# A change to a kernel

A Trainium2 kernel in raw Bass. Each change is traced through the code before it is run; then its result is given, and at the end why.

## The inputs

The reference program's inputs, by name, type and shape:

~~~text
x: float32 [8, 256, 128]
ctx_1024: float32 [8, 256, 128]
mask_BxS_ik0: int32 [8, 256]
mask_Bx1x1xS2_ff0: float32 [8, 1, 1, 256]
L0_ffn_W1: float32 [512, 128]
L0_ffn_b1: float32 [512]
L0_ffn_W2: float32 [128, 512]
L0_ffn_b2: float32 [128]
L1_xattn_Wq: float32 [128, 1024]
L1_xattn_Wkv: float32 [128, 2048]
L1_xattn_Wout: float32 [1024, 128]
L1_xattn_bout: float32 [128]
L1_ffn_bn_gamma: float32 [128]
L1_ffn_bn_beta: float32 [128]
L1_ffn_w_q: float32 [2048, 128]
L1_ffn_keys_p: float32 [8, 32, 2, 128]
L1_ffn_down: float32 [8192, 128]
L1_ffn_up: float32 [8192, 128]
L2_xattn_Wq: float32 [128, 128]
L2_xattn_bq: float32 [128]
L2_xattn_Wk: float32 [128, 128]
L2_xattn_bk: float32 [128]
L2_xattn_Wv: float32 [128, 128]
L2_xattn_bv: float32 [128]
L2_xattn_Wo: float32 [128, 128]
L2_xattn_bo: float32 [128]
L2_ffn_w_red: float32 [128, 16]
L2_ffn_wg: float32 [8, 16]
L2_ffn_W1: float32 [8, 128, 256]
L2_ffn_b1: float32 [8, 256]
L2_ffn_W2: float32 [8, 256, 128]
L2_ffn_b2: float32 [8, 128]
L3_xattn_Wq: float32 [128, 1024]
L3_xattn_Wk: float32 [128, 1024]
L3_xattn_Wv: float32 [128, 1024]
L3_xattn_Wo: float32 [1024, 128]
L3_ffn_gate_w: float32 [8, 128]
L3_ffn_we_gate: float32 [8, 128, 128]
L3_ffn_we_up: float32 [8, 128, 128]
L3_ffn_we_down: float32 [8, 128, 128]
L3_ffn_ws_gate: float32 [256, 128]
L3_ffn_ws_up: float32 [256, 128]
L3_ffn_ws_down: float32 [128, 256]
~~~

## The kernel

This version passes the check below. Parts that the changes do not touch are left out, as marked.

~~~python
from contextlib import ExitStack
import concourse.bass as bass
from concourse import mybir
from concourse.alu_op_type import AluOpType as ALU
ACT = mybir.ActivationFunctionType
AX = mybir.AxisListType.X
F32 = mybir.dt.float32
BF16 = mybir.dt.bfloat16
I32 = mybir.dt.int32
U32 = mybir.dt.uint32
P = 128
D = 128
BATCH, SEQ = 8, 256
TOKENS = BATCH * SEQ
TILES = TOKENS // P
TPB = SEQ // P
HEADS = 16
PAIRS = HEADS // 2
STEPS = PAIRS // 2
# ... lines 20 to 26 left out
NEWTON = 3
# ... lines 28 to 30 left out
def take_counts(layer, c):
    layer.ctx, layer.xn, layer.ln, layer.stat, layer.stages = c["ctx"], c["xn"], c["ln"], c["stat"], c["stages"]
class Wide:
    def __init__(self, kind, base, number):
        self.kind, self.wide, self.number = kind, True, number
        take_counts(self, base)
        self.pairs = number * BATCH * PAIRS
        self.batches, self.values = number * BATCH, number * BATCH * 4
        self.after = dict(base, ctx=base["ctx"] + BATCH, xn=base["xn"] + TPB * BATCH, ln=base["ln"] + BATCH,
                          stat=base["stat"] + 7 * BATCH, stages=base["stages"] + 1)
class Narrow:
    def __init__(self, kind, base, number):
        self.kind, self.wide, self.number = kind, False, number
        take_counts(self, base)
        self.after = dict(base, ctx=base["ctx"] + (BATCH if kind == "raw" else 0), xn=base["xn"] + TPB * BATCH, ln=base["ln"] + BATCH,
# ... lines 46 to 50 left out
def known_below(g, n):
    return isinstance(g, int) and g < n
def build(nc, w, out, layers):
    with ExitStack() as ctx:
# ... lines 55 to 58 left out
        x = sb("x", [P, TILES, D])
        xn_all = sb("xn_all", [P, TILES, D])
# ... lines 61 to 77 left out
        xn = sb("xn", [P, TPB, D])
        xnT = sb("xnT", [P, SEQ])
        QT = sb("QT", [P, PAIRS, SEQ])
        KM = sb("KM", [P, PAIRS, 2, SEQ])
        VP = sb("VP", [P, TPB, HEADS, P])
        both = sb("both", [P, 4096])
        OT = sb("OT", [P, PAIRS, SEQ])
# ... lines 85 to 88 left out
        QA, OTN = OT[:, 0:4, :], OT[:, 4:8, :].rearrange("p a b -> p (a b)")
# ... lines 90 to 112 left out
        WO1 = W1ALL[:, 3072:4096].rearrange("p (j d) -> p j d", j=PAIRS)
# ... lines 114 to 116 left out
        WO3 = sb("WO3", [P, PAIRS, D])
        WQ2, WK2, WV2, WO2 = (sb(n, [P, D]) for n in ("WQ2", "WK2", "WV2", "WO2"))
        bq2, bk2 = (sb(n, [P, 1]) for n in ("bq2", "bk2"))
        bo1, bo2, bq2row = (sb(n, [P, D]) for n in ("bo1", "bo2", "bq2row"))
        bv2 = sb("bv2", [P, D])
        psum = ctx.enter_context(nc.psum_tensor("bank", [P, 8 * GROUP], F32))
        bank = [psum[:, i * GROUP:(i + 1) * GROUP] for i in range(8)]
# ... lines 124 to 150 left out
        w_pt = [sem("w_pt0"), sem("w_pt1")]
        w_av, w_ot = sem("w_av"), sem("w_ot")
        w_qk, w_qk_out, w_v, w_v_out = sem("w_qk"), sem("w_qk_out"), sem("w_v"), sem("w_v_out")
        w_ln, w_ln_out, w_out, w_added = sem("w_ln"), sem("w_ln_out"), sem("w_out"), sem("w_added")
# ... lines 155 to 157 left out
        def seed(dve, variance, lo, hi, at):
            dve.tensor_scalar(veps[:, lo:hi], variance, EPS, None, ALU.add).then_inc(stat_step, 1)
            dve.tensor_scalar(vhalf[:, lo:hi], variance, EPS, -0.5, ALU.add, ALU.mult).then_inc(stat_step, 1)
# ... lines 161 to 164 left out
            dve.tensor_scalar(rstd[:, lo:hi].bitcast(I32), vbits[:, lo:hi], -1.0, RSQRT_SEED,
                              ALU.mult, ALU.add).then_inc(seed_ready, 1)
        S = dict(
            x=x, xn_all=xn_all, xnT_all=xnT_all, ident=ident, identB=identB, bank=bank, psum=psum, outT=outT, QT=QT, OT=OT,
# ... lines 169 to 172 left out
        zero = {k: 0 for k in ("ctx", "xn", "ln", "stat", "stages")}
# ... lines 174 to 184 left out
        for A in plan:
# ... lines 186 to 196 left out
        def _(sp):
# ... lines 198 to 214 left out
            for A in layers_attn:
                more = A is not layers_attn[-1]
# ... lines 217 to 229 left out
                if more:
                    sp.wait_ge(ctx_ready, A.ctx + BATCH)
                    sp.dma_start(ctxT_in[:], ctxT_v[:, 0:SEQ]).then_inc(ctx_in, 16)
                if A is layers_attn[0]:
                    for kind, pairs in layer_weights:
                        if kind.startswith("ffn"):
                            ffn.loads(sp, kind)
                        for dst, name in pairs:
                            src = w["bq2" if name == "bq2row" else name]
                            if name in ("bo1", "bo2", "bq2row"):
                                src = src.rearrange("p o -> o p").broadcast_to([P, D])
                            sp.dma_start(dst[:], src).then_inc(w_in[layer_of[kind]], 16)
            for kind, pairs in layer_weights:
                sp.wait_ge(w_in[layer_of[kind]], 16 * (len(pairs) or ffn.n_loads(kind)))
# ... lines 244 to 259 left out
        def own_queries(m, i):
            flat = XA[:, m % 2, i].rearrange("p s d -> p (s d)")
            return bass.AP(tensor=flat.tensor, offset=flat.offset, ap=[list(flat.ap[0]), [32, 4], [D + 8, 4], [1, 8]])
# ... lines 263 to 267 left out
        def narrow_tensor(pe, A):
            WQ, WK, WV, WO = weights.get(A.kind, (None,) * 4)
# ... lines 270 to 304 left out
            def out_product(b, where):
                for i in range(TPB):
                    last = pe.matmul(where[:, i * D:(i + 1) * D], XO[:, SEQ + i * P:SEQ + (i + 1) * P], WO[:],
                                     start=True, stop=True)
                last.then_inc(n_out, 1)
# ... lines 310 to 418 left out
            for b in narrow_steps():
# ... lines 420 to 438 left out
                if biased_kind and m < BATCH:
                    queries_by_token(m)
                    if m >= 3:
                        pe.wait_ge(n_ot, 2 * A.g(b) + 1)
                        out_product(m - 3, bank[0])
            if biased_kind:
                for back in range(BATCH - 3, BATCH):
# ... lines 446 to 454 left out
                    out_product(back, home)
# ... lines 456 to 539 left out
        def narrow_vector(dve, A, following):
            biased_kind = A.kind == "bias"
            def normalise(m):
                dve.wait_ge(newton_step, LN_CHAIN * (A.ln + m + 1))
                if m >= 1:
                    dve.wait_ge(n_ln, A.lns(m - 1))
                    if not biased_kind:
                        dve.wait_ge(n_xa, A.g(m - 1) + 1)
                for i in range(TPB):
                    dve.tensor_scalar(xn[:, i, :], x[:, TPB * m + i, :], mv[:, i, 0:1], rstd[:, i:i + 1],
                                      ALU.subtract, ALU.mult).then_inc(xn_ready, 1)
# ... lines 551 to 553 left out
            def queries(m):
# ... lines 555 to 557 left out
                for i in range(TPB):
                    last = dve.tensor_tensor(own_queries(m, i),
                                             bank[2][:, SEQ + i * P:SEQ + (i + 1) * P].rearrange(
                                                 "p (r s c) -> p r s c", r=4, s=4),
                                             bq2row[:].rearrange("p (r s c) -> p r s c", r=4, s=4), ALU.add)
                last.then_inc(n_xa, 1)
            def add_out(b, where):
                dve.wait_ge(n_out, b + 1)
                dve.wait_ge(n_biased, b + 1)
                xb = x[:, TPB * b:TPB * b + TPB, :]
                dve.tensor_tensor(xb, where[:, 0:SEQ].rearrange("p (i d) -> p i d", i=TPB), xb, ALU.add)\
# ... lines 569 to 577 left out
            def reduce_half(n, k, r, src):
                i = 1 if k < 2 else 0
                flat = XA[:, n % 2, i].rearrange("p s d -> p (s d)")
                if k < 2:
                    first, dims = 2 * k * D + (0 if k else 16) + 32 * r, [[32, 2], [D, 2]]
                    src = src.rearrange("p (r s n) -> p r s n", r=2, s=2)
                else:
                    first, dims = 16 + 32 * r, [[32, 2], [2 * D - 16, 2], [D, 2]]
# ... lines 586 to 601 left out
            if not A.stages:
# ... lines 603 to 605 left out
                dve.tensor_reduce(slabmask[:], headmask[:].rearrange("p (r s) -> p s r", s=4), AX, ALU.add)\
                   .then_inc(n_masks, 1)
                dve.tensor_reduce(oneat[:], ident[:].rearrange("p (r c) -> p c r", c=32)[:, 0:32:16, :], AX, ALU.add)\
                   .then_inc(n_masks, 1)
                dve.wait_ge(n_masks, 2)
                dve.tensor_scalar(notat[:], oneat[:], -1.0, 1.0, ALU.mult, ALU.add).then_inc(n_masks, 1)
            normalise(0)
# ... lines 613 to 617 left out
            for b in narrow_steps():
# ... lines 619 to 629 left out
                if m < BATCH:
                    normalise(m)
# ... lines 632 to 655 left out
        def narrow_pool(pool, A):
            biased_kind = A.kind == "bias"
            def key_forms(m):
# ... lines 659 to 665 left out
                for s in range(4):
                    last = pool.tensor_scalar(KMS[:, s, :], src, slabmask[:, s:s + 1], zero1[:],
                                              ALU.mult, ALU.add)
# ... lines 669 to 671 left out
                for half_ in range(2):
                    at = 1 - half_
                    last = pool.tensor_scalar(KV[:, m % 2, half_, :], src, notat[:, at:at + 1], oneat[:, at:at + 1],
                                              ALU.mult, ALU.add)
# ... lines 676 to 683 left out
            def own_values(m):
# ... lines 685 to 688 left out
                if m >= 2:
                    pool.wait_ge(n_av, 2 * A.g(m - 2) + 2)
                for kt in range(TPB):
                    to = VPN[:, m % 2, kt, :, :, 0:8].rearrange("p s r c -> p r s c")
                    if biased_kind:
                        last = pool.tensor_tensor(to, values_all[:, TPB * m + kt, :].rearrange(
                            "p (r s c) -> p r s c", r=4, s=4),
                            bv2[:].rearrange("p (r s c) -> p r s c", r=4, s=4), ALU.add)
                    else:
                        last = pool.tensor_copy(to, ctxN[:, kt, :].rearrange("p (r s c) -> p r s c", r=4, s=4))
                last.then_inc(n_vp, 1)
            def bias_residual(m):
                pool.wait_ge(xn_ready, A.xn + TPB * m + TPB)
                xb = x[:, TPB * m:TPB * m + TPB, :]
                pool.tensor_tensor(xb, xb, bo2[:].unsqueeze(1).broadcast_to([P, TPB, D]), ALU.add).then_inc(n_biased, 1)
            def add_heads(b):
                pool.wait_ge(n_fin, 2 * A.g(b) + 2)
                xb = x[:, TPB * b:TPB * b + TPB, :]
                pool.tensor_tensor(xb, xb, heads_all[:, TPB * b:TPB * b + TPB, :], ALU.add).then_inc(n_added0, 1)
            if not A.stages:
                pool.memset(c15[:], 1.5).then_inc(zeros_done, 1)
                pool.memset(zero1[:], 0.0).then_inc(zeros_done, 1)
                pool.wait_ge(zeros_done, 2)
                clear(pool, A)
            rsqrt(pool, 0, TPB, A.ln)
            if not A.stages:
                pool.wait_ge(n_masks, 3)
            if biased_kind:
                pool.wait_ge(w_in[layer_of[A.kind]], 16 * 9)
                key_forms(0)
                bias_residual(0)
            else:
                key_forms(0)
                own_parts(0)
            own_values(0)
            for b in narrow_steps():
                m = b + 2
                if m < BATCH:
                    rsqrt(pool, 0, TPB, A.ln + m)
                    if not biased_kind:
                        own_parts(m)
                    else:
                        bias_residual(m)
                    key_forms(m)
                    own_values(m)
                if b >= 0 and not biased_kind:
                    add_heads(b)
        def clear(pool, A):
            pool.memset(VP[:], 0.0).then_inc(zeros_done, 1)
            pool.wait_ge(zeros_done, A.zeros - 1)
            pool.memset(VPN[:].rearrange("p b t s r c -> p (b t s r) c")[:, :, 8:9], 1.0).then_inc(zeros_done, 1)
        def wide_parts(eng, step):
            for u in range(STEPS):
                step("first", 0, u)
            with eng.Fori(1, BATCH - 1) as b:
                for u in range(STEPS):
                    step("loop", b, u)
            for u in range(STEPS):
                step("last", BATCH - 1, u)
        def steps_back(b, u, n):
            return (b, u - n) if u >= n else (b - 1, u - n + STEPS)
        def wide_scores(t):
            return psum[:, (t % 2) * 2 * GROUP:(t % 2 + 1) * 2 * GROUP].rearrange("p (h i k) -> p h i k", h=2, i=TPB)
        def wide_tensor(pe, A):
            WQ, WK, WV, WO = weights[A.kind]
            def pair(b, t):
                return A.pairs + PAIRS * b + t
            def heads(b, u):
                return A.pairs // 2 + STEPS * b + u
            def norm(b):
                pe.wait_ge(xn_ready, A.xn + TPB * b + TPB)
                if not known_below(b, 1):
                    pe.wait_ge(w_v_out, A.values + 4 * b)
                for i in range(TPB):
                    last = pe.transpose(bank[6][:, i * P:(i + 1) * P], xn[:, i, :], ident[:])
                last.then_inc(w_ln, 1)
            def queries_keys(b, j):
                g = pair(b, j)
                if not known_below(g, 1):
                    pe.wait_ge(w_qk_out, g)
# ... lines 769 to 774 stand in the diff
            def values(b, v, heads_so_far):
                half_, kt = v // 2, v % 2
                if heads_so_far is not None:
                    pe.wait_ge(w_ot, heads_so_far)
                elif v == 0:
                    pe.wait_ge(w_ln_out, A.batches + b + 1)
                else:
# ... lines 782 to 793 stand in the diff
                g = pair(b, t)
                pe.wait_ge(w_qk_out, g + 1)
                if not known_below(g, 2):
                    pe.wait_ge(w_neg, 4 * g - 4)
                s = wide_scores(t)
                for i in range(TPB):
                    for h in range(2):
                        rows = slice(64 * h, 64 * h + 64)
                        last = pe.matmul(s[:, h, i, :], QK[rows, t, 0, i * P:(i + 1) * P], QK[rows, t, 1, :],
                                         start=True, stop=True)
                last.then_inc(w_scores, 1)
            def transposes(b, t):
                g = pair(b, t)
                for i in range(TPB):
# ... lines 808 to 815 stand in the diff
                            last = pe.transpose(bank[4 + i][:, n * P:(n + 1) * P],
                                                PRW[:, t % 4, h, i, kt * P:(kt + 1) * P], ident[:])
                    last.then_inc(w_turned, 1)
            def weighted(b, u):
                for i in range(TPB):
                    pe.wait_ge(w_pt[i], pair(b, 2 * u + 2))
                if not known_below(heads(b, u), 1):
                    pe.wait_ge(w_ot, heads(b, u))
                if u == 0:
                    pe.wait_ge(w_v_out, A.values + 4 * b + 3)
                else:
                    pe.wait_ge(w_v_out, A.values + 4 * b + 4)
                if not (isinstance(b, int) and b == BATCH - 1):
                    if u == 1:
                        pe.wait_ge(w_ln_out, A.batches + b + 2)
                    elif u >= 2:
                        pe.wait_ge(w_v_out, A.values + 4 * b + 3 + u)
                for t in (2 * u, 2 * u + 1):
                    for kt in range(TPB):
                        for h in range(2):
                            rows = slice(64 * h, 64 * h + 64)
                            last = pe.matmul(bank[6][rows, (t % 2) * SEQ:(t % 2 + 1) * SEQ],
                                             VW[:, kt, (2 * t + h) * 64:(2 * t + h + 1) * 64],
                                             PTW[:, t % 2, h, kt, :], start=kt == 0, stop=kt == TPB - 1)
                    last.then_inc(w_av, 1)
            def step(part, b, u):
                more, behind = part != "last", part != "first"
                for t in (2 * u, 2 * u + 1):
                    scores(b, t)
                if behind or u >= 2:
                    weighted(*steps_back(b, u, 2))
                heads_so_far = heads(b, u - 1) if behind or u >= 2 else None
                if u < 3:
                    queries_keys(b, 2 * u + 2)
                elif more:
                    queries_keys(b + 1, 0)
                if behind or u >= 1:
                    bt, ut = steps_back(b, u, 1)
                    transposes(bt, 2 * ut)
                if u < 3:
                    values(b, u + 1, heads_so_far)
                elif more:
                    values(b + 1, 0, heads_so_far)
                if u < 3:
                    queries_keys(b, 2 * u + 3)
                elif more:
                    queries_keys(b + 1, 1)
                if behind or u >= 1:
                    transposes(bt, 2 * ut + 1)
# ... lines 865 to 871 stand in the diff
            norm(0)
            queries_keys(0, 0)
            values(0, 0, None)
            queries_keys(0, 1)
            wide_parts(pe, step)
            last_b = BATCH - 1
            weighted(last_b, 2)
            transposes(last_b, 6)
            transposes(last_b, 7)
            weighted(last_b, 3)
            out_product(last_b, PAIRS * BATCH)
        def wide_scalar(act, A):
            def pair(b, t):
                return A.pairs + PAIRS * b + t
            def heads(b, u):
                return A.pairs // 2 + STEPS * b + u
            def queries_keys(b, j):
                act.wait_ge(w_qk, pair(b, j) + 1)
                act.activation(QK[:, j, :, :], bank[7][:].rearrange("p (a n) -> p a n", a=2), ACT.Copy)\
                   .then_inc(w_qk_out, 1)
            def exps(b, t, tiles):
                g = pair(b, t)
                for i in tiles:
                    for h in range(2):
                        act.wait_ge(w_neg, 4 * g + 2 * i + h + 1)
                        p = PRW[:, t % 4, h, i, :]
                        last = act.activation(p, p, ACT.Exp, scale=-1.0, bias=wneg[:, t % 4, h, i:i + 1],
                                              accum_out=wsum[:, t % 4, h, i:i + 1])
                if tiles[-1] == TPB - 1:
                    last.then_inc(w_exp, 1)
            def copy_pt(b, t):
                g = pair(b, t)
                if not known_below(g, 2):
                    act.wait_ge(w_av, g - 1)
                act.wait_ge(w_turned, 2 * g + 2)
                act.activation(PTW[:, t % 2, :, :, P:2 * P], bank[5][:].rearrange("p (h i q) -> p h i q", h=2, i=TPB),
                               ACT.Copy).then_inc(w_pt[1], 1)
            def heads_out(b, u):
                act.wait_ge(w_av, pair(b, 2 * u + 2))
                if u == 0 and not known_below(b, 1):
                    act.wait_ge(w_out, A.batches + b)
                act.activation(OT[:, 2 * u:2 * u + 2, :], bank[6][:].rearrange("p (t q) -> p t q", t=2), ACT.Copy)\
                   .then_inc(w_ot, 1)
            def step(part, b, u):
                more, behind = part != "last", part != "first"
                exps(b, 2 * u, (0, 1))
                exps(b, 2 * u + 1, (0,))
                if behind or u >= 2:
                    heads_out(*steps_back(b, u, 2))
                exps(b, 2 * u + 1, (1,))
                if behind or u >= 1:
                    bt, ut = steps_back(b, u, 1)
                    copy_pt(bt, 2 * ut)
                if u < 3:
                    queries_keys(b, 2 * u + 3)
                elif more:
                    queries_keys(b + 1, 1)
                if behind or u >= 1:
                    copy_pt(bt, 2 * ut + 1)
            act.wait_ge(stage_done, A.stages)
            queries_keys(0, 1)
            wide_parts(act, step)
            last_b = BATCH - 1
            heads_out(last_b, 2)
            copy_pt(last_b, 6)
            copy_pt(last_b, 7)
            heads_out(last_b, 3)
        def wide_vector(dve, A, following):
            def pair(b, t):
                return A.pairs + PAIRS * b + t
            def penalty(b):
                if A.kind == "rows":
                    dve.tensor_copy(pen[:, 0:TPB], rowpen[:, bass.ds(TPB * b, TPB)]).then_inc(w_pen, 1)
                else:
                    dve.tensor_copy(pen[:], keymask[:, bass.ds(b * SEQ, SEQ)]).then_inc(w_pen, 1)
            def normalise(b):
                dve.wait_ge(newton_step, LN_CHAIN * (A.ln + b + 1))
                for i in range(TPB):
                    dve.tensor_scalar(xn[:, i, :], x[:, TPB * b + i, :], mv[:, i, 0:1], rstd[:, i:i + 1],
                                      ALU.subtract, ALU.mult).then_inc(xn_ready, 1)
            def norm_out(b):
                dve.wait_ge(w_ln, A.batches + b + 1)
                if not known_below(b, 1):
                    dve.wait_ge(w_qk, A.pairs + PAIRS * b)
                dve.tensor_copy(xnT[:], bank[6][:, 0:SEQ]).then_inc(w_ln_out, 1)
            def queries_keys(b, j):
                dve.wait_ge(w_qk, pair(b, j) + 1)
                dve.tensor_copy(QK[:, j, :, :], bank[7][:].rearrange("p (a n) -> p a n", a=2)).then_inc(w_qk_out, 1)
            def values(b, v):
                half_, kt = v // 2, v % 2
                dve.wait_ge(w_v, A.values + 4 * b + v + 1)
                if not known_below(b, 1):
                    dve.wait_ge(w_av, A.pairs + PAIRS * (b - 1) + (4 if half_ == 0 else PAIRS))
                dve.tensor_copy(VW[:, kt, half_ * GROUP:(half_ + 1) * GROUP], bank[6][:]).then_inc(w_v_out, 1)
            def add_out(b):
                dve.wait_ge(w_out, A.batches + b + 1)
# ... lines 968 to 974 stand in the diff
                s = wide_scores(t)
                dve.wait_ge(w_pen, A.batches + b + 1)
                dve.wait_ge(w_scores, g + 1)
                if not known_below(g, 4):
                    dve.wait_ge(w_turned, 2 * (g - 3))
                if not known_below(g, 1):
                    dve.wait_ge(w_turn, g)
                dve.memset(scratch[:, 1:2], 0.0).then_inc(w_turn, 1)
                for i in range(TPB):
                    mask = pen[:, i:i + 1].broadcast_to([P, SEQ]) if A.kind == "rows" else pen[:]
                    for h in range(2):
                        dve.tensor_tensor_reduce(PRW[:, t % 4, h, i, :], s[:, h, i, :], mask, -1.0, BIG, ALU.add,
                                                 ALU.min, wneg[:, t % 4, h, i:i + 1]).then_inc(w_neg, 1)
            def inverses(b, t):
                g = pair(b, t)
                dve.wait_ge(w_exp, g + 1)
                dve.reciprocal(winv[:, t % 4], wsum[:, t % 4]).then_inc(w_inv, 1)
            def copy_pt(b, t):
                g = pair(b, t)
                if not known_below(g, 2):
                    dve.wait_ge(w_av, g - 1)
                dve.wait_ge(w_turned, 2 * g + 1)
                dve.tensor_copy(PTW[:, t % 2, :, :, 0:P], bank[4][:].rearrange("p (h i q) -> p h i q", h=2, i=TPB))\
                   .then_inc(w_pt[0], 1)
            def step(part, b, u):
                more, behind = part != "last", part != "first"
                maxima(b, 2 * u)
                maxima(b, 2 * u + 1)
                inverses(b, 2 * u)
                if u < 3:
                    queries_keys(b, 2 * u + 2)
                elif more:
# ... lines 1007 to 1026 stand in the diff
                if u == 1 and behind:
                    add_out(b - 1)
            normalise(0)
            if A.kind == "rows":
                dve.wait_ge(rowmask_in, 16)
                dve.tensor_scalar(rowpen[:], rowmask[:], -1.0, PENALTY, ALU.add, ALU.mult).then_inc(rowpen_ready, 1)
                dve.wait_ge(rowpen_ready, 1)
                dve.wait_ge(w_in[layer_of[A.kind]], 16 * WIDE_LOADS[A.kind])
            else:
                dve.wait_ge(keymask_in, 16)
            penalty(0)
            norm_out(0)
            queries_keys(0, 0)
            values(0, 0)
            wide_parts(dve, step)
            last_b = BATCH - 1
            copy_pt(last_b, 6)
            copy_pt(last_b, 7)
            if following:
                ffn.early_stats(dve, following)
            add_out(last_b)
            dve.wait_ge(w_added, A.batches + BATCH)
            dve.nop().then_inc(stage_done, 1)
        def wide_pool(pool, A):
            def step(part, b, u):
                for t in (2 * u, 2 * u + 1):
                    pool.wait_ge(w_inv, A.pairs + PAIRS * b + t + 1)
                    for i in range(TPB):
                        p = PRW[:, t % 4, :, i, :]
# ... lines 1056 to 1064 stand in the diff
                    pool.tensor_tensor(xb, xb, bo1[:].unsqueeze(1).broadcast_to([P, TPB, D]), ALU.add)\
                        .then_inc(biased, 1)
            rsqrt(pool, 0, TPB, A.ln)
            if A.kind == "rows":
                pool.wait_ge(w_in[layer_of[A.kind]], 16 * WIDE_LOADS[A.kind])
            wide_parts(pool, step)
        @block.tensor
        def _(pe):
            for A in plan:
                if isinstance(A, Wide):
                    wide_tensor(pe, A)
                elif isinstance(A, Narrow):
                    narrow_tensor(pe, A)
                else:
                    ffn.tensor(pe, A)
        @block.scalar
        def _(act):
            for A in plan:
                if isinstance(A, Wide):
                    wide_scalar(act, A)
                elif isinstance(A, Narrow):
                    narrow_scalar(act, A)
                else:
                    ffn.scalar(act, A)
        def norm_stats(dve, A, b):
            base = A.stat + 7 * b
            for i in range(TPB):
                dve.bn_stats(stats[:, i, :], x[:, TPB * b + i, :]).then_inc(stat_step, 1)
            dve.wait_ge(stat_step, base + 2)
            own_wait(dve)
            for i in range(TPB):
                dve.bn_aggr(mv[:, i, :], stats[:, i, :]).then_inc(stat_step, 1)
            dve.wait_ge(stat_step, base + 4)
            seed(dve, mv[:, 0:TPB, 1], 0, TPB, base + 4)
        def take_context(dve, A, b):
            dve.wait_ge(ctx_in, 16 * (A.ctx + b + 1))
            dve.tensor_copy(ctxT[:], ctxT_in[:]).then_inc(ctx_ready, 1)
        def start_vector(dve, A):
            if A.kind != "bias":
                take_context(dve, A, 0)
            norm_stats(dve, A, 0)
        @block.vector
        def _(dve):
            ffn.setup_vector(dve)
            for A, following in zip(plan, plan[1:] + [None]):
                if isinstance(A, Wide):
                    wide_vector(dve, A, following)
                elif isinstance(A, Narrow):
                    narrow_vector(dve, A, following)
                else:
                    ffn.vector(dve, A, lambda: following and start_vector(dve, following))
        def rsqrt(pool, lo, hi, ln, rounds=range(NEWTON)):
            step = LN_CHAIN * ln
            if 0 in rounds:
                pool.wait_ge(seed_ready, ln + 1)
            y, a = rstd[:, lo:hi], ntmp[:, lo:hi]
            for k in rounds:
                if k:
                    pool.wait_ge(newton_step, step + 4 * k)
                pool.tensor_tensor(a, y, y, ALU.mult).then_inc(newton_step, 1)
                pool.wait_ge(newton_step, step + 4 * k + 1)
                pool.tensor_tensor(a, a, vhalf[:, lo:hi], ALU.mult).then_inc(newton_step, 1)
                pool.wait_ge(newton_step, step + 4 * k + 2)
                pool.tensor_tensor(a, a, c15[:, lo:hi], ALU.add).then_inc(newton_step, 1)
                pool.wait_ge(newton_step, step + 4 * k + 3)
                pool.tensor_tensor(y, y, a, ALU.mult).then_inc(newton_step, 1)
        def ready_next(pool, A):
            if A.wide:
                wq = weights[A.kind][0]
                pool.wait_ge(w_in[layer_of[A.kind]], 16 * WIDE_LOADS[A.kind])
                pool.tensor_scalar(wq[:], wq[:], 64 ** -0.5, 1.0, ALU.mult, ALU.mult).then_inc(wq_ready, 1)
            else:
                clear(pool, A)
        @block.gpsimd
        def _(pool):
            for A, following in zip(plan, plan[1:] + [None]):
                if isinstance(A, Wide):
                    wide_pool(pool, A)
                elif isinstance(A, Narrow):
                    narrow_pool(pool, A)
                else:
                    ffn.pool(pool, A, rsqrt, lambda: following and ready_next(pool, following))
class FeedForward:
    def __init__(self, kind, base):
# ... lines 1149 to 1152 left out
        self.after = dict(base, xn=base["xn"] + TILES, ln=base["ln"] + norms,
# ... lines 1154 to 1163 left out
def feed_forward(nc, ctx, sb, sem, S, w):
    x, xn_all, xnT_all, ident, identB = (S[n] for n in ("x", "xn_all", "xnT_all", "ident", "identB"))
    bank, outT, QT, OT, both, KM, VP = (S[n] for n in ("bank", "outT", "QT", "OT", "both", "KM", "VP"))
# ... lines 1167 to 1175 left out
    above, below = OT[:, 0:2, :].rearrange("p a b -> p (a b)"), OT[:, 2:4, :].rearrange("p a b -> p (a b)")
    absjunk = OT[:, 4:6, :].rearrange("p a b -> p (a b)")
# ... lines 1178 to 1180 left out
    downT, up = sb("downT", [P, NE_USED]), sb("up", [P, CHUNKS, D])
# ... lines 1182 to 1185 left out
    sims = OT[:].rearrange("p a b -> p (a b)").rearrange("p (g n) -> p g n", g=4)
# ... lines 1187 to 1192 left out
    F1, F2 = sb("F1", [P, EXPERTS, 256]), sb("F2", [P, 16, D])
    f1b = sb("f1b", [P, 16])
    b2pad = sb("b2pad", [P, D])
    b2parts = sb("b2parts", [P, 3, D], BF16)
# ... lines 1197 to 1204 left out
    before = sb("before", [P, P], BF16)
# ... lines 1206 to 1216 left out
    shared_out = OT[:].rearrange("p (g a) b -> p g (a b)", g=GROUPS)
# ... lines 1218 to 1276 left out
    def norm_vector(dve, A):
        tile_stats(dve, EARLY, TILES, A.stat + 2 * EARLY + 3)
        for n, (lo, hi) in enumerate(((0, EARLY), (EARLY, TILES))):
            dve.wait_ge(newton_step, LN_CHAIN * (A.ln + n + 1))
# ... lines 1281 to 1299 left out
    def add_vector(dve, A, g, home):
# ... lines 1301 to 1304 left out
        dve.tensor_tensor(xg, home[:].rearrange("p (i d) -> p i d", i=TPG), xg, ALU.add).then_inc(added[A.index], 1)
# ... lines 1306 to 1359 left out
    def vector0(dve, A, before_last):
        def ternary():
            dve.wait_ge(abs_sum, 1)
            dve.tensor_scalar(half[:], bank[6][:, 0:2], 1.0 / (512 * D), 1e-8, ALU.mult, ALU.max)\
# ... lines 1364 to 1369 left out
            for n, wt in enumerate((W1T, W2T)):
# ... lines 1371 to 1377 left out
                dve.tensor_tensor(wt[:], wt[:], below, ALU.add).then_inc(tern_step, 1)
# ... lines 1379 to 1398 left out
    def tensor1(pe, A):
# ... lines 1400 to 1417 left out
        def upper(i, t):
            pe.wait_ge(mixed, 2 * i + 2)
            for c in range(CHUNKS):
                last = pe.matmul(bank[7][:, 0:D], HG[:, t % 2, c, :], up[:, c, :],
# ... lines 1422 to 1504 left out
    def pool1(pool, A):
        def step(first, last_, i, t):
            pool.wait_ge(sims_ready, i + 1)
            s = sims[:, t % 4, :].rearrange("p (h q k) -> p h q k", h=PK_HEADS, q=2)
            for h in range(PK_HEADS):
# ... lines 1510 to 1512 left out
                pool.tensor_tensor(dst, s[:, h, 0, :].unsqueeze(2).broadcast_to([P, NK, NK]),
                                   s[:, h, 1, :].unsqueeze(1).broadcast_to([P, NK, NK]), ALU.add)\
                    .then_inc(sum_ready, 1)
        steps1(pool, step)
    def vector1(dve, A, before_last):
# ... lines 1518 to 1527 left out
        dve.wait_ge(newton_step, LN_CHAIN * (A.ln + 3))
# ... lines 1529 to 1540 left out
        def combine(i, t):
            dve.wait_ge(top_done, 16 * i + 16)
            pair = top[:, t % 2].rearrange("p (h q) k -> p h q k", q=2)
            for lo, hi, n, at in BANDS:
                dst = combos[:, :, at:at + (hi - lo) * n].rearrange("p h (a b) -> p h a b", b=n)
                dve.tensor_tensor(dst, pair[:, :, 0, lo:hi].unsqueeze(3).broadcast_to([P, PK_HEADS, hi - lo, n]),
                                  pair[:, :, 1, 0:n].unsqueeze(2).broadcast_to([P, PK_HEADS, hi - lo, n]), ALU.add)\
# ... lines 1548 to 1561 left out
        def add_tile(i):
            dve.wait_ge(back_done[1], i + 1)
            xi = x[:, bass.ds(i, 1), :].rearrange("p a d -> p (a d)")
            dve.tensor_tensor(xi, bank[7][:, 0:D], xi, ALU.add).then_inc(added[1], 1)
# ... lines 1566 to 1637 left out
    def pool3(pool, A):
# ... lines 1639 to 1644 left out
        def add(g):
            pool.wait_ge(sh_out, g + 1)
            xg = x[:, TPG * g:TPG * g + TPG, :]
            pool.tensor_tensor(xg, xg, shared_out[:, g, :].rearrange("p (i d) -> p i d", i=TPG), ALU.add)\
                .then_inc(sh_added, 1)
        for q in range(2 * GROUPS):
            product(q)
            if q >= 5 and q % 2 == 1:
                add((q - 5) // 2)
        add(GROUPS - 2)
        add(GROUPS - 1)
# ... lines 1656 to 1688 left out
    def gate_vector(dve, A):
# ... lines 1690 to 1715 left out
        if k == 1:
            link(dve.tensor_tensor(oh2[:], wide(gt["idxf"][:, :, 1]), iota, ALU.is_equal))
            dve.tensor_tensor(picks[:], oh1[:], oh2[:], ALU.add).then_inc(count_done, 1)
        dve.wait_ge(gexp_done, k + 1)
        link(dve.tensor_reduce(gs["z"][:], e8[:], AX, ALU.add))
# ... lines 1721 to 1723 left out
        else:
            link(dve.tensor_tensor(gs["p1"][:], e8[:, :, 0], gs["zi"][:], ALU.mult))
            link(dve.tensor_tensor(gs["p2"][:], e8[:, :, 1], gs["zi"][:], ALU.mult))
            link(dve.tensor_tensor(gs["den"][:], gs["p1"][:], gs["p2"][:], ALU.add))
            link(dve.tensor_scalar(gs["den"][:], gs["den"][:], 1e-20, None, ALU.add))
# ... lines 1729 to 1733 left out
            link(dve.tensor_tensor(comb[:], oh1[:], oh2[:], ALU.add))
# ... lines 1735 to 1757 left out
    def prepare_vector(dve):
# ... lines 1759 to 1761 left out
        dve.tensor_reduce(wnorm[:, 0:1], wsq[:], AX, ALU.add).then_inc(gate_w_step, 1)
# ... lines 1763 to 1958 left out
    def pool(pool_, A, rsqrt, clear_next):
        rsqrt(pool_, 0, EARLY, A.ln)
        rsqrt(pool_, EARLY, TILES, A.ln + 1)
        pool_.wait_ge(stage_done, A.stages)
        clear_next()
        if A.kind == "ffn1":
            rsqrt(pool_, 0, 1, A.ln + 2)
# ... lines 1966 to 1972 left out
def kernel(**inputs):
# ... lines 1974 to 1985 left out
    return y.transpose(1, 0, 2).reshape(BATCH, SEQ, D)
def lay_out(np, ml_dtypes, **i):
# ... lines 1988 to 1995 left out
    b2pad = np.zeros((P, D), np.float32)
# ... lines 1997 to 2000 left out
    a = dict(
        x=c(i["x"].reshape(TILES, P, D).transpose(1, 0, 2)),
        ctxT=c(ctx.reshape(TOKENS, D).T),
        ctx=c(ctx.reshape(BATCH, TPB, P, D).transpose(0, 2, 1, 3)),
# ... lines 2005 to 2010 left out
        W2T=c(i["L0_ffn_W2"].T.reshape(4, P, D).transpose(1, 0, 2).reshape(P, 512)),
        WQ1=c(i["L1_xattn_Wq"]), WK1=c(wkv[:, :1024]), WV1=c(wkv[:, 1024:]),
        WO1=c(i["L1_xattn_Wout"].reshape(PAIRS, P, D).transpose(1, 0, 2)), bo1=col(i["L1_xattn_bout"]),
        gamma=col(i["L1_ffn_bn_gamma"]), beta=col(i["L1_ffn_bn_beta"]),
        WKQ=c(i["L1_ffn_w_q"].reshape(16, P, D).transpose(1, 0, 2)),
        keysT=c(i["L1_ffn_keys_p"].transpose(3, 0, 2, 1).reshape(P, 512)),
        downT=c(i["L1_ffn_down"][:NE_USED].T), up=c(i["L1_ffn_up"][:NE_USED].reshape(CHUNKS, P, D).transpose(1, 0, 2)),
        WQ2=c(i["L2_xattn_Wq"].T), WK2=c(i["L2_xattn_Wk"].T), WV2=c(i["L2_xattn_Wv"].T), WO2=c(i["L2_xattn_Wo"].T),
        bq2=col(i["L2_xattn_bq"]), bk2=col(i["L2_xattn_bk"]), bo2=col(i["L2_xattn_bo"]),
        bv2=c(np.broadcast_to(i["L2_xattn_bv"], (P, D))),
        F1=c(i["L2_ffn_W1"].transpose(1, 0, 2)), f1b=c(i["L2_ffn_b1"].reshape(16, P).T),
        F2=c(i["L2_ffn_W2"].reshape(16, P, D).transpose(1, 0, 2)), b2pad=b2pad,
        wredT=c(i["L2_ffn_w_red"].T), wg=c(i["L2_ffn_wg"]),
        sel=sel.astype(bf), iota8=c(np.broadcast_to(np.arange(8, dtype=np.float32), (P, 8))),
        before=(np.arange(P)[:, None] < np.arange(P)[None, :]).astype(bf),
        WQ3=c(i["L3_xattn_Wq"]), WK3=c(i["L3_xattn_Wk"]), WV3=c(i["L3_xattn_Wv"]),
        WO3=c(i["L3_xattn_Wo"].reshape(PAIRS, P, D).transpose(1, 0, 2)),
# ... lines 2028 to 2030 left out
        SD=c(i["L3_ffn_ws_down"].T.reshape(2, P, D).transpose(1, 0, 2)),
    )
    return a, (P, TILES, D)
~~~

## The check

Each version is built for the chip and then run in the instruction-level simulator with its race detector on. The run must end, and the outputs must be finite and agree with the reference within bounds. A version can fail by a data race, a semaphore race, a deadlock, NaN or inf, wrong values, a read of memory that it has not written, or a refusal by the build. The simulator fills memory that was never written with NaN and refuses most reads of bytes that still belong to an earlier tile.

## Change 1, to the kernel above

~~~diff
--- before.py
+++ after.py
@@ -769,6 +769,8 @@
                 if j == 0:
                     pe.wait_ge(ctx_ready, A.ctx + b + 1)
                     pe.wait_ge(w_ln_out, A.batches + b + 1)
+                if j == 6 and not known_below(b, 1):
+                    pe.wait_ge(w_added, A.batches + b)
                 pe.matmul(bank[7][:, 0:SEQ], WQ[:, j * P:(j + 1) * P], xnT[:], start=True, stop=True)
                 pe.matmul(bank[7][:, SEQ:2 * SEQ], WK[:, j * P:(j + 1) * P], ctxT[:],
                           start=True, stop=True).then_inc(w_qk, 1)
@@ -782,12 +784,12 @@
                     pe.wait_ge(w_v_out, A.values + 4 * b + v)
                 pe.matmul(bank[6][:], ctxT[:, kt * P:(kt + 1) * P], WV[:, half_ * GROUP:(half_ + 1) * GROUP],
                           start=True, stop=True).then_inc(w_v, 1)
-            def out_product(b, turned):
+            def out_product(b, copied):
                 pe.wait_ge(w_ot, heads(b + 1, 0))
-                pe.wait_ge(w_pt[1], A.pairs + turned)
+                pe.wait_ge(w_qk_out, A.pairs + copied)
                 for i in range(TPB):
                     for j in range(PAIRS):
-                        last = pe.matmul(bank[5][:, i * D:(i + 1) * D], OT[:, j, i * P:(i + 1) * P], WO[:, j, :],
+                        last = pe.matmul(bank[7][:, i * D:(i + 1) * D], OT[:, j, i * P:(i + 1) * P], WO[:, j, :],
                                          start=(j == 0), stop=(j == PAIRS - 1))
                 last.then_inc(w_out, 1)
             def scores(b, t):
@@ -808,8 +810,6 @@
                     pe.wait_ge(w_norm, 2 * g + i + 1)
                     if not known_below(g, 1):
                         pe.wait_ge(w_pt[i], g)
-                    if t == 2 and i == 1 and not known_below(b, 1):
-                        pe.wait_ge(w_added, A.batches + b)
                     for h in range(2):
                         for kt in range(TPB):
                             n = h * TPB + kt
@@ -865,7 +865,7 @@
                 if u == 2 and more:
                     norm(b + 1)
                 if u == 1 and behind:
-                    out_product(b - 1, PAIRS * b + 2)
+                    out_product(b - 1, PAIRS * b + 4)
             pe.wait_ge(stage_done, A.stages)
             pe.wait_ge(w_in[layer_of[A.kind]], 16 * WIDE_LOADS[A.kind])
             pe.wait_ge(wq_ready, A.number + 1)
@@ -968,7 +968,7 @@
                 if A.kind == "rows":
                     dve.wait_ge(biased, b + 1)
                 xb = x[:, bass.ds(TPB * b, TPB), :]
-                dve.tensor_tensor(xb, bank[5][:, 0:SEQ].rearrange("p (i d) -> p i d", i=TPB), xb, ALU.add)\
+                dve.tensor_tensor(xb, bank[7][:, 0:SEQ].rearrange("p (i d) -> p i d", i=TPB), xb, ALU.add)\
                    .then_inc(w_added, 1)
             def maxima(b, t):
                 g = pair(b, t)
@@ -1007,20 +1007,20 @@
                     queries_keys(b + 1, 0)
                 if u == 0 and more:
                     norm_stats(dve, A, b + 1)
+                if behind or u >= 1:
+                    bt, ut = steps_back(b, u, 1)
+                    copy_pt(bt, 2 * ut)
                 inverses(b, 2 * u + 1)
                 if u == 3 and more:
                     penalty(b + 1)
-                if behind or u >= 1:
-                    bt, ut = steps_back(b, u, 1)
-                    copy_pt(bt, 2 * ut)
                 if u < 3:
                     values(b, u + 1)
                 elif more:
                     values(b + 1, 0)
-                if u == 2 and more:
-                    normalise(b + 1)
                 if behind or u >= 1:
                     copy_pt(bt, 2 * ut + 1)
+                if u == 1 and more:
+                    normalise(b + 1)
                 if u == 2 and more:
                     norm_out(b + 1)
                     take_context(dve, A, b + 1)
@@ -1056,9 +1056,7 @@
                         pool.tensor_tensor(p, p, winv[:, t % 4, :, i:i + 1].broadcast_to([P, 2, SEQ]),
                                            ALU.mult).then_inc(w_norm, 1)
                 if u == 0 and part != "last":
-                    rsqrt(pool, 0, TPB, A.ln + b + 1, [0, 1])
-                if u == 1 and part != "last":
-                    rsqrt(pool, 0, TPB, A.ln + b + 1, [2])
+                    rsqrt(pool, 0, TPB, A.ln + b + 1)
                 if u == 1 and A.kind == "rows":
                     pool.wait_ge(xn_ready, A.xn + TPB * b + TPB)
                     xb = x[:, bass.ds(TPB * b, TPB), :]
~~~

### Trace

1. The hunks, in order.
 - `queries_keys` (PE): new wait `w_added >= A.batches + b` at `j == 6`, before the bank 7 matmuls.
 - `out_product` (PE): the target moves from bank 5 to bank 7, cols 0:256. The wait on `w_pt[1]` becomes a wait on `w_qk_out >= A.pairs + copied`.
 - `transposes` (PE): the `w_added` wait at `t == 2, i == 1` is removed.
 - PE `step`: the argument becomes `PAIRS * b + 4`.
 - `add_out` (DVE): reads bank 7.
 - DVE `step`: `copy_pt(bt, 2*ut)` moves before `inverses(b, 2*u+1)`, and `normalise(b+1)` moves from u=2 to u=1.
 - `wide_pool`: all three Newton rounds run at u=0.

2. New `j == 6` wait. Could it deadlock? `queries_keys(b, 6)` is issued at PE step u=2 through `queries_keys(b, 2 * u + 2)`. It needs `add_out(b-1)`, which ends DVE step u=1. That waits for `w_out`, given by `out_product(b-1, ...)` at the end of PE step u=1, and for `biased >= b`, raised by Pool in the previous batch. All precede on their own queues. DVE in u=1 needs `w_scores` of pairs (b,2),(b,3), `w_qk`, `w_turned` and `w_v`, which PE issues in u=1 before `out_product`. No cycle arises here. The wait also protects the `add_out` read of bank 7 from pair 6's matmuls.

3. Who else uses bank 7? `queries_keys(b, j)` on PE writes it: cols 0:256 with WQ, cols 256:512 with WK. The readers are DVE for even j (`dve.tensor_copy(QK[:, j, :, :], bank[7]...`) and ACT for odd j (`act.activation(QK[:, j, :, :], bank[7]...`), each followed by `w_qk_out` +1. Every `queries_keys` waits `w_qk_out >= g`, so copies strictly alternate with products. The count after the copy of pair (b,j) is A.pairs + 8b + j + 1.

4. How many pairs have been written to bank 7 when `out_product(b-1, PAIRS*b + 4)` is reached? For b=1, with A.pairs = 0:
 - the previous u=3 issued (1,0) and (1,1), so g = 8, 9;
 - u=0 issued `queries_keys(1,2)` and (1,3), so g = 10, 11;
 - u=1 issued `queries_keys(1,4)` and (1,5), so g = 12, 13, and only afterwards, at the end of the step, `out_product(0, 12)`.
 Pair g=13 has been copied when `w_qk_out` is 14. The wait is for 12. `queries_keys(1,5)` itself already waited for 13, and `scores(1,3)` for 12, so the new wait is met at once and adds nothing.

5. Does another wait close the gap between ACT's copy of pair (1,5) and the overwrite? PE after `queries_keys(1,5)` runs `transposes(1,1)`, which waits `w_norm >= 2g+i+1` with g=9 and `w_pt[i] >= 9`. ACT's order in step u=1 is `exps` of pairs 2 and 3 with `heads_out(0,3)` between, then `copy_pt(1,0)`, `queries_keys(1,5)`, `copy_pt(1,1)`. `w_pt[1] >= 9` is met by `copy_pt(1,0)`, which stands before the bank 7 copy. `w_norm` for pair 9 comes from Pool after `inverses(1,1)` on DVE, which depends on `exps(1,1)` in ACT's step u=0. Both are too early.

6. The other wait in `out_product` is `w_ot >= heads(1, 0)` = 4, met by `heads_out(0,3)`, also before ACT's copy. The old form waited `w_pt[1] >= 8b + 2`, i.e. `copy_pt(b,1)`, which stands after ACT's `queries_keys(b,5)`. That wait went with this hunk, and with it the order that would have covered the read. So ACT's read of bank 7 and PE's write of cols 0:256 have no order between them.

7. Is the first batch affected? For b=0, `behind` is false, so no product runs. In loop trips b=1..6 and in the last part b=7 the same gap occurs: needed 8b+6, waited 8b+4. The final `out_product(last_b, PAIRS * BATCH)` waits for 64, which is all pairs, and is covered. The Trainium skill's PSUM page says TensorE writing and ScalarE reading one bank × quadrant at once is a collision that the chip does not arbitrate, and that the guard belongs on the bank. Both accesses span all 128 partitions, so quadrants do not separate them.

8. DVE reorder: could `copy_pt(b, 2u-2)` before `inverses(b, 2u+1)` lock up? It waits for `w_turned` of a transpose whose `w_norm` rests on inverses from the previous DVE step. PE reaches that transpose after `weighted` two steps back and `queries_keys(b, 2u+2)`, needing `w_qk_out` of (b,2u+1), copied by ACT one step earlier. This closes without needing `inverses(b, 2u+1)`.

9. `normalise(b+1)` at u=1: it overwrites `xn`, read last by PE `norm(b)`; DVE's earlier `norm_out(b)` waited `w_ln`. It needs `newton_step` of 12 more (three rounds of four), which Pool finishes at u=0 after `seed_ready` from `norm_stats(b+1)` at DVE u=0. The Pool bias touches tiles of b and waits for their `xn_ready`; `normalise(b+1)` reads other tiles. It is ordered.

10. Removal of the `t == 2` wait: bank 5 now holds only transposes, guarded by `w_pt[i]`. Nothing else there needs `w_added`.

11. Weighing. No cycle was found, and operands are legal (TensorE writes PSUM within one bank; DVE takes one PSUM input). The fault is step 5: the first `out_product` of a wide layer, at b=1, u=1, writes bank 7 unordered with ACT's copy of pair (1,5). The missing order holds on every schedule, so the race detector should report it before values are compared. If the overwrite came early, QK would hold wrong values, but that is schedule-dependent and later. The forecast is a data race on bank 7.

Verdict before the run: it fails with a data race (chance of passing: 4 in 100).

### Result

The version failed with a data race.

~~~text
PsumBankConflict: PSUM bank conflict (core 0): Activation READ(bank) and the earlier PE WRITE(bank) both use PSUM bank 7, partitions 0-31, and nothing orders them: the earlier instruction is PE instruction #1086 and engine Activation is only synchronized with PE instructions through #1072.
Prior Instruction I-1715 :  PE Matmult out=[dt.float32@bank_set+3584:[[4096, 128], [1, 128]]] in=[dt.float32@sb_W1ALL_set+3712:[[4096, 128], [1, 128]], dt.float32@sb_OT_set+1280:[[2048, 128], [1, 128]]] start_tensor_calc=False stop_tensor_calc=False tile_size=(128, 128) tile_position=(0, 0) 
Current Instruction I-6740 : ACT Activation wait:S[w_qk]>=R[Activation_tmp_6737] out=[dt.float32@sb_KM_set+2560:[[4096, 128], [1, 512]]] in=[dt.float32@bank_set+3584:[[4096, 128], [1, 512]], 0, 1, 0] func=ActivationFunctionType.Copy  update:S[w_qk_out]++1
~~~

## Trying a fix

Steps 4 to 6 found it: the message's PE matmul #1086, the j = 5 product of `out_product`, conflicts with ACT's `queries_keys(b, 5)` read of bank 7. ACT is synchronized only through #1072. The repair must make `out_product` wait for six copies, not four.

~~~diff
--- before.py
+++ after.py
@@ -866,5 +866,5 @@
                     norm(b + 1)
                 if u == 1 and behind:
-                    out_product(b - 1, PAIRS * b + 4)
+                    out_product(b - 1, PAIRS * b + 6)
             pe.wait_ge(stage_done, A.stages)
             pe.wait_ge(w_in[layer_of[A.kind]], 16 * WIDE_LOADS[A.kind])
~~~

At A.pairs + 8b + 6 both copies, DVE's of pair 4 and ACT's of pair 5, precede the overwrite; pair 6's product comes later on PE and waits for `w_added`. The new wait could deadlock, but ACT's copy needs only maxima, `weighted` and transposes that PE issues or enables before `out_product`. Moving `normalise` and the Newton rounds might hide a second fault; their printed orders hold, so a pass is likely. Chance of passing: 92 in 100.

The patched version passed the check.

The run confirms the count of 8b+6 and that the moved `normalise` and Newton rounds hide no second fault in the simulator; the patched version was not run on a chip. The patch cures the fault: the product in bank 7 now waits for ACT's copy of pair (b,5). The forecast's "needs only maxima, `weighted` and transposes" is false: that copy also waits for `w_qk` from pair (b,5)'s product, issued earlier on PE.

## Why change 1 failed

The deciding rule is that accesses by two engines to one PSUM bank and quadrant need an order between them. It is the message's rule, and the Trainium skill's PSUM page agrees. Before change 1 the product went to bank 5, and `pe.wait_ge(w_pt[1], A.pairs + turned)` ordered it after ACT's `copy_pt` out of that bank. A chip could be harmed: the write and the read can collide unarbitrated, and pair (b,5) can be overwritten before its copy.

The trace in hindsight. Steps 4 to 7 decided it, and their counts hold.

One false phrase, in step 3: "Every `queries_keys` waits `w_qk_out >= g`". At g=0 `known_below(g, 1)` skips the wait. This does not touch the finding.

The patched version keeps the `w_added` wait at j=6, the moved `copy_pt` and `normalise`, and the three Newton rounds at u=0, so the doubts closed in steps 2 and 8 to 10 are settled for the simulator, for the hunks together.

To carry over. When a product is moved to a PSUM bank that other engines drain, count the increments through the last copy issued before the overwrite and compare that with the wait. On a semaphore that only rises, as here, a threshold that an earlier wait for the same semaphore on the same queue already reaches or exceeds orders nothing new.
